# A change to a kernel

A Trainium2 kernel in raw Bass. Each change is traced through the code before it is run; then its result is given, and at the end why.

## The inputs

From the reference program:

~~~python
kernel_name = 'mk_seq_postln_d1_jaxref_r8_22b81a'
_drawn_inputs = setup_inputs
def setup_inputs(seed: int=0):
    np.random.seed(seed)
    _w = jnp.asarray
    def _L0_attn_setup():
        import jax, jax.numpy as jnp
        import numpy as np
        DIM = 512
        N_HEADS = 32
        N_KV_HEADS = 8
        HEAD_DIM = DIM // N_HEADS
        N_REP = N_HEADS // N_KV_HEADS
        ROPE_BASE = 500000.0
        B, S = (2, 256)
        def _rope_cos_sin(seq_len, head_dim):
            inv_freq = 1.0 / ROPE_BASE ** (jnp.arange(0, head_dim, 2, dtype=jnp.float32) / head_dim)
            t = jnp.arange(seq_len, dtype=jnp.float32)
            freqs = jnp.outer(t, inv_freq)
            return (jnp.cos(freqs), jnp.sin(freqs))
        def _apply_rope(x, cos, sin):
            half = x.shape[-1] // 2
            x1, x2 = (x[..., :half], x[..., half:])
            return jnp.concatenate([x1 * cos - x2 * sin, x2 * cos + x1 * sin], axis=-1)
        key = jax.random.key(seed)
        k1, k2, k3 = jax.random.split(key, 3)
        x = jax.random.normal(k1, (B, S, DIM), dtype=jnp.float32)
        qkv_out = (N_HEADS + 2 * N_KV_HEADS) * HEAD_DIM
        w_qkv = jax.random.normal(k2, (qkv_out, DIM), dtype=jnp.float32) * DIM ** (-0.5)
        w_o = jax.random.normal(k3, (DIM, DIM), dtype=jnp.float32) * DIM ** (-0.5)
        return {'x': x, 'w_qkv': w_qkv, 'w_o': w_o}
    _L0_attn_in = _L0_attn_setup()
    def _L0_ffn_setup():
        import jax, jax.numpy as jnp
        import numpy as np
        B, S, D, O, E, R = (4, 256, 512, 512, 8, 16)
        SCALING = 32.0 / 16.0
        MAX_THRESHOLD = 0.125
        key = jax.random.key(seed)
        ks = jax.random.split(key, 8)
        return {'x': jax.random.normal(ks[0], (B, S, D), jnp.float32), 'W_base': jax.random.normal(ks[1], (O, D), jnp.float32) * (1.0 / np.sqrt(D)), 'b_base': jax.random.normal(ks[2], (O,), jnp.float32) * 0.02, 'W_gate': jax.random.normal(ks[3], (E, D), jnp.float32) * (1.0 / np.sqrt(D)), 'W_thr': jax.random.normal(ks[4], (D,), jnp.float32) * (1.0 / np.sqrt(D)), 'b_thr': jax.random.normal(ks[5], (1,), jnp.float32) * 0.02, 'A_w': jax.random.normal(ks[6], (E, R, D), jnp.float32) * (1.0 / np.sqrt(D)), 'B_w': jax.random.normal(ks[7], (E, O, R), jnp.float32) * (1.0 / np.sqrt(R))}
    _L0_ffn_in = _L0_ffn_setup()
    _d = {'L0_attn_x': _L0_attn_in['x'], 'L0_attn_w_qkv': _L0_attn_in['w_qkv'], 'L0_attn_w_o': _L0_attn_in['w_o'], 'L0_ffn_W_base': _L0_ffn_in['W_base'], 'L0_ffn_b_base': _L0_ffn_in['b_base'], 'L0_ffn_W_gate': _L0_ffn_in['W_gate'], 'L0_ffn_W_thr': _L0_ffn_in['W_thr'], 'L0_ffn_b_thr': _L0_ffn_in['b_thr'], 'L0_ffn_A_w': _L0_ffn_in['A_w'], 'L0_ffn_B_w': _L0_ffn_in['B_w']}
    _x0 = _d['L0_attn_x']
    _d['L0_attn_x'] = jax.random.normal(jax.random.fold_in(jax.random.key(seed), 1), (4, 256, 512), dtype=_x0.dtype)
    del _x0
    return _d
def setup_inputs(seed=0):
    import zlib
    import numpy as np
    out = dict(_drawn_inputs(seed))
    spreads = {}
    factors = {'L0_ffn_b_base': 5.53}
    for name, (base, spread) in spreads.items():
        noise = np.random.default_rng([zlib.crc32(name.encode()), seed]).standard_normal(out[name].shape)
        drawn = base * np.exp(spread * noise) if base else spread * noise
        out[name] = jnp.asarray(drawn.astype(out[name].dtype))
    for name, factor in factors.items():
        out[name] = (out[name] * factor).astype(out[name].dtype)
    return out
~~~

## The kernel

This version passes the check below. Parts that the changes do not touch are left out, as marked.

~~~python
from contextlib import ExitStack
import math
import concourse.bass as bass
from concourse import mybir
F32 = mybir.dt.float32
F32R = mybir.dt.float32r
BF16 = mybir.dt.bfloat16
F16 = mybir.dt.float16
ALU = mybir.AluOpType
ACT = mybir.ActivationFunctionType
AX = mybir.AxisListType
P = 128
B, S, D = 4, 256, 512
NT = S // P
KC = D // P
G, R, DH = 8, 4, 16
H = G * R
QK = (R + 1) * P
QKV = QK + G * DH
E, LR = 8, 16
AG = E * LR + E + 2
EPS = 1e-5
SCALING = 2.0
MAX_THRESHOLD = 0.125
SCALE = 1.0 / math.sqrt(DH)
Q_PARTS = (0, 1, 0, 1, 2, 0)
K_PARTS = (0, 0, 1, 1, 0, 2)
ROWS = 16 * len(Q_PARTS)
PAIRS = G // 2
QUAD = 2 * DH
UNITS = B * G
PCOLS = R * S + R * P
MASKED = -1e37
WARM_UP = 56
WAIT_WARM = 130
PROBS = 3
KEEP = 24
GROUP = 2
GROUPS = G // GROUP
V_RING = 3
LAG_ST, LAG_PV = 4, 5
STEPS = UNITS + LAG_PV
PLAN = {
# ... lines 44 to 55 left out
SPLIT_STEP = {(1, 0): 2, (1, 1): 3, (1, 2): 5, (2, 0): 8, (2, 1): 9, (2, 2): 11, (3, 0): 14, (3, 1): 15, (3, 2): 19}
FILL_STEP = {1: 5, 2: 11, 3: 20}
CHUNK_STEP = (1, 2, 4, 5, 6, 7, 8, 10, 11, 12)
KINDS = {"q": "qkv", "w": "wo", "y": "yT", "a": "adapt", "f": "ffn", "h": "hT"}
X_TOK_STEP = (11, 20, 28, 33)
def build(nc, xT, x, wqkv, wo, wb, ag, bw, bbase, bthr, tab, out):
    ctx = ExitStack()
    with ctx:
        def sb(name, shape, dt):
            return ctx.enter_context(nc.sbuf_tensor(name, shape, dt))
        def sem(name):
            return ctx.enter_context(nc.semaphore(name))
        raw = sb("raw", [P, 3 * QKV], F32)
        s_buf, y_buf = (raw[:, i * NT * D:(i + 1) * NT * D].rearrange("p (t d) -> p t d", t=NT) for i in range(2))
        h_w = raw[:, 2 * NT * D:2 * NT * D + NT * E * LR].rearrange("p (t n) -> p t n", t=NT)
# ... lines 71 to 98 left out
        mean_var = sb("mean_var", [P, NT, 2], F32)
        var_eps = sb("var_eps", [P, NT], F32)
        rstd = sb("rstd", [P, NT], F32)
# ... lines 102 to 112 left out
        late_hT = [spare_hi[:, 2 * KC * S + i * S:2 * KC * S + (i + 1) * S].rearrange("p (t q) -> p t q", t=NT)
                   for i in range(2)]
        ident = sb("ident", [P, P], F32)
# ... lines 116 to 120 left out
        half = sb("half", [P, NT], F32)
        score = [ctx.enter_context(nc.psum_tensor(f"score{i}", [P, 512], F32)) for i in range(2)]
        st = [ctx.enter_context(nc.psum_tensor(f"st{i}", [P, 512], F32)) for i in range(2)]
        o_ps = ctx.enter_context(nc.psum_tensor("o_ps", [P, 512], F32))
        accs = [ctx.enter_context(nc.psum_tensor(f"acc{i}", [P, 512], F32)) for i in range(2)]
        turn_ps = ctx.enter_context(nc.psum_tensor("turn", [P, 512], F32))
        raw_in = [sem(f"raw_in{i}") for i in range(3)]
        raw_hi = sem("raw_hi")
        raw_lo = sem("raw_lo")
        first_in = [sem(f"first_in{i}") for i in range(4)]
        xT_in, x_in, small_in, tab_in = sem("xT_in"), sem("x_in"), sem("small_in"), sem("tab_in")
        xT_hi_done, xT_lo_done = sem("xT_hi_done"), sem("xT_lo_done")
        consts, ones = sem("consts"), sem("ones")
        acc_full, acc_free, h_copied = sem("acc_full"), sem("acc_free"), sem("h_copied")
        turn_full, turn_free = sem("turn_full"), sem("turn_free")
        swap_done, rope_done, rest_done = sem("swap_done"), sem("rope_done"), sem("rest_done")
        v_step = sem("v_step")
        part_done = [sem(f"part_done{i}") for i in range(3)]
        aug_in = [sem(f"aug_in{i}") for i in range(2)]
        max_in = [sem(f"max_in{i}") for i in range(2)]
        score_full, score_free = sem("score_full"), sem("score_free")
        st_full, exp_done, masked = sem("st_full"), sem("exp_done"), sem("masked")
        pv_done, o_read, attn_done, attn_hi, attn_lo = sem("pv_done"), sem("o_read"), sem("attn_done"), sem("attn_hi"), sem("attn_lo")
        turn_hi = sem("turn_hi")
        stat_done, rstd_done, ln_done, yb_done = sem("stat_done"), sem("rstd_done"), sem("ln_done"), sem("yb_done")
        gate_act, gate_dve, hw_done = sem("gate_act"), sem("gate_dve"), sem("hw_done")
        dve_chain, pool_chain = sem("dve_chain"), sem("pool_chain")
        stored = [sem(f"stored{i}") for i in range(NT)]
        def s_of(b):
            return late_s if b % 2 else s_buf
        def y_of(b):
            return late_y if b % 2 else y_buf
        def yT_of(b):
            return late_yT if b % 2 else (yT_hi, yT_lo)
        def hT_of(b):
            return late_hT if b % 2 else (hT_hi, hT_lo)
        LN, EVAC = ("wo", "ffn"), ("qkv", "wo", "ffn")
        ACC, TURN = ("qkv", "wo", "adapt", "ffn"), ("max", "yT", "hT")
        def pieces(j, late):
            found = []
            for word in PLAN.get(j, "|").split("|")[late].split():
                name, _, q = word.partition(".")
                found.append(((KINDS[name[0]], int(name[1]), int(name[2])), int(q) if q else None))
            return found
        def turns(j, late):
            now = [task for task, q in pieces(j, late) if q is None]
            if not late and j % GROUP == 0 and 0 < j <= UNITS:
                now.insert(0, ("max", (j - 1) // G, (j // GROUP - 1) % GROUPS))
            return now
        def dense_of(j):
            return [task for late in (False, True) for task, q in pieces(j, late) if q == 3]
# ... lines 172 to 174 left out
        def nth(task, kinds):
            return sum(t[0] in kinds for t in order[:order.index(task)])
# ... lines 177 to 184 left out
        def bank(task):
            return banks[task]
        def last_user(task):
            users = [t for t in begun if banks[t] is banks[task]]
            i = users.index(task)
            return users[i - 1] if i else None
# ... lines 191 to 199 left out
        def held(n):
            if n < first_chunks:
                place = (raw[:, 0:2 * S], raw[:, 2 * S:4 * S], raw[:, 4 * S:8 * S], x_tok[:, :, :].rearrange("p t d -> p (t d)"))[n]
                return place.rearrange("p (k n) -> p k n", n=S)
            return raw[:, slot(n) * QKV:slot(n) * QKV + chunks[n][1]]
        def slot(n):
            return (n - first_chunks) % 3
        def landed(n):
            return first_in[n] if n < first_chunks else raw_in[slot(n)]
        def arrived(n):
            return 16 if n < first_chunks else 16 * ((n - first_chunks) // 3 + 1)
        def turned_pair(n):
            if n == 0 or n > 2:
                return swapped[:, :], roped_cos[:, :]
            return prob[:, n - 1, 0:2 * S], prob[:, n - 1, 2 * S:4 * S]
        chunk_step = {n: CHUNK_STEP[n - first_chunks] for n in range(first_chunks, len(chunks))}
        first_step = {b: min(j for j in PLAN if f"q{b}0.0" in PLAN[j]) for b in (2, 3)}
        def copies(b):
            return 2 * len(Q_PARTS) * (b // 2 + 1) + (Q_PARTS.count(0) if b % 2 == 0 else 0)
        block = ctx.enter_context(nc.Block())
        @block.sync
        def _(sp):
            def load_chunk(n):
                if n >= first_chunks:
                    sp.wait_ge(raw_lo, max(n - 2, first_chunks))
                sp.dma_start(held(n), chunks[n][0]).then_inc(landed(n), 16)
            def load_xT(b):
                if b:
                    sp.wait_ge(xT_lo_done, b)
                sp.dma_start(xT_raw[:, :, :], xT[b]).then_inc(xT_in, 16)
            def fill_aug(b, kinds):
                i = b % 2
                if b >= 2:
                    sp.wait_ge(st_full, 3 * G * (b - 1))
                for n in kinds:
                    sp.wait_ge(part_done[n], 3 * (b + 1))
                    for s in range(len(Q_PARTS)):
                        if Q_PARTS[s] == n:
# ... lines 238 to 242 left out
            def fill_first(tasks, kinds):
                heads = slice(2 * tasks[0], 2 * tasks[-1] + 2)
                for n in kinds:
                    sp.wait_ge(part_done[n], tasks[-1] + 1)
                    for s in range(len(Q_PARTS)):
                        if Q_PARTS[s] == n:
                            q = q_aug[0][s:ROWS:len(Q_PARTS), :, :].rearrange("p (g r) t -> p g r t", r=R)
                            sp.dma_start(q[:, :, heads, :], part[n][:, heads, :]).then_inc(aug_in[0], 16)
            def fill_max(b, k):
                n = GROUPS * b + k
                sp.wait_ge(turn_free, nth(("max", b, k), TURN) + 1)
                for c in range(2):
                    sp.dma_start(q_aug[b % 2][ROWS + c:ROWS + c + 1, GROUP * R * k:GROUP * R * (k + 1), :],
                                 m_part[c][:, :]).then_inc(max_in[n % 2], 16)
            load_xT(0)
            for n in range(first_chunks):
                load_chunk(n)
            sp.dma_start(tables[:, :, :], tab).then_inc(tab_in, 16)
            load_xT(1)
            sp.dma_start(b_row[:, :], bbase).then_inc(small_in, 16)
            sp.dma_start(b_thr[:, :], bthr).then_inc(small_in, 16)
            fill_first((0,), (0,))
            fill_first((1,), (0,))
            fill_first((0, 1), (1,))
            sp.wait_ge(part_done[0], 3)
            for s in range(len(K_PARTS)):
                if K_PARTS[s] == 0:
                    sp.dma_start(k_aug[0][s:ROWS:len(K_PARTS), :, :], part[0][:, R, :]).then_inc(aug_in[0], 16)
            fill_first((0, 1), (2,))
            def store(b, t):
                sp.wait_ge(ln_done, nth(("ffn", b, t), LN) + 1)
                sp.dma_start(out[b][:, t, :], s_of(b)[:, t, :]).then_inc(stored[t], 16)
            for j in range(STEPS):
                for n in chunk_step:
                    if chunk_step[n] == j + 1:
                        load_chunk(n)
                for b in range(B):
                    if b > 1 and j == max(first_step[b] - 4, 0):
                        load_xT(b)
                    if j == X_TOK_STEP[b]:
                        if b:
                            sp.wait_ge(acc_free, nth(("wo", b - 1, 1), EVAC) + 1)
                        sp.dma_start(x_tok[:, :, :], x[b]).then_inc(x_in, 16)
                for kind, b, t in turns(j, False):
                    if kind == "max":
                        fill_max(b, t)
                for b in range(1, B):
                    if j == FILL_STEP[b]:
                        fill_aug(b, (0,))
                    if j == FILL_STEP[b] + 1:
                        fill_aug(b, (1, 2))
                for kind, b, t in dense_of(j - 2):
                    if kind == "ffn":
                        store(b, t)
            for kind, b, t in dense_of(STEPS - 1) + dense_of(STEPS):
                if kind == "ffn":
                    store(b, t)
            for t in range(NT):
                sp.wait_ge(stored[t], 16 * B)
        @block.tensor
        def _(pe):
            def take(task, kinds, full, free):
                n = nth(task, kinds)
                if n:
                    pe.wait_ge(free, n)
            def three(dst, a_hi, a_lo, b_hi, b_lo, first, last):
                pe.matmul(dst, a_hi, b_hi, start=first, stop=False)
                pe.matmul(dst, a_hi, b_lo, start=False, stop=False)
                return pe.matmul(dst, a_lo, b_hi, start=False, stop=last)
            def bank_free(task):
                owner = last_user(task)
                if owner is None:
                    if task in tail:
                        pe.wait_ge(score_free, 3 * UNITS)
                elif owner[0] == "adapt":
                    pe.wait_ge(h_copied, owner[1] + 1)
                else:
                    pe.wait_ge(acc_free, nth(owner, EVAC) + 1)
            def dense_quarter(task, q):
                kind, b, t = task
# ... lines 323 to 346 left out
                elif kind == "adapt":
                    tt = q // 2
                    pe.wait_ge(turn_free, nth(("yT", b, tt), TURN) + 1)
                    for k in (2 * (q % 2), 2 * (q % 2) + 1):
                        if b == 0 and q == 0:
# ... lines 352 to 354 left out
                else:
# ... lines 356 to 363 left out
                    else:
                        if q == 0:
                            pe.wait_ge(turn_free, nth(("yT", b, t), TURN) + 1)
                        last = three(acc[:, :], yT_of(b)[0][:, t, q, :], yT_of(b)[1][:, t, q, :], wb_hi[:, q, :], wb_lo[:, q, :],
                                     q == 0, False)
                    if kind == "ffn" and q == KC - 1 and b < B - 1:
                        pe.wait_ge(turn_free, nth(("hT", b, t), TURN) + 1)
                        last = three(acc[:, :], hT_of(b)[0][:, t, :], hT_of(b)[1][:, t, :], bw_hi[:, :], bw_lo[:, :], False, True)
                if q == 3 and not (kind == "ffn" and b == B - 1):
                    last.then_inc(acc_full, 1)
            def adapters(t):
                pe.wait_ge(turn_free, nth(("hT", B - 1, t), TURN) + 1)
                three(bank(("ffn", B - 1, t))[:, :], late_hT[0][:, t, :], late_hT[1][:, t, :], bw_hi[:, :], bw_lo[:, :],
                      False, True).then_inc(acc_full, 1)
# ... lines 378 to 428 left out
                        last = pe.matmul(o_ps[QUAD * r:QUAD * (r + 1), odd * S + kb * P:(odd + 1) * S],
                                         v_one[:, b % V_RING, kb, g, :], (late if kb else early)[:, r, :],
                                         start=(not odd and kb == 0), stop=True, skip_group_check=True)
                last.then_inc(pv_done, 1)
            def max_turn(b, k):
                take(("max", b, k), TURN, turn_full, turn_free)
                pe.wait_ge(score_free, 3 * GROUP * (GROUPS * b + k + 1))
                pe.transpose(turn_ps[0:NT * GROUP * R, 0:P], neg_max[:, (GROUPS * b + k) % 2, :, :].rearrange("p h t -> p (h t)"),
                             ident[:, :]).then_inc(turn_full, 1)
            def turn_rows(task, src, ready, count):
                take(task, TURN, turn_full, turn_free)
                pe.wait_ge(ready, count)
                for k in range(KC):
                    last = pe.transpose(turn_ps[:, k * P:(k + 1) * P], src[:, k * P:(k + 1) * P], ident[:, :])
                last.then_inc(turn_full, 1)
            def turn(task):
                kind, b, t = task
                if kind == "max":
                    max_turn(b, t)
                if kind == "yT":
                    turn_rows(task, y_of(b)[:, t, :], ln_done, nth(("wo", b, t), LN) + 1)
                if kind == "hT":
                    take(task, TURN, turn_full, turn_free)
                    pe.wait_ge(hw_done, b + 1)
                    pe.transpose(turn_ps[:, 0:P], h_w[:, t, :], ident[:, :]).then_inc(turn_full, 1)
            def keep_warm(task):
                bank_free(task)
                for _ in range(KEEP):
                    pe.matmul(bank(task)[:, 0:P], ident_b[:, :], ident_b[:, :], start=True, stop=True)
            def dense(j, late):
                for task, q in pieces(j, late):
                    if q is None:
                        turn(task)
                    else:
                        dense_quarter(task, q)
            pe.wait_ge(consts, 2)
            for _ in range(WARM_UP):
                pe.matmul(score[0][:, 0:P], ident_b[:, :], ident_b[:, :], start=True, stop=True)
            for i in range(3):
                for q in range(4):
                    dense_quarter(("qkv", 0, i), q)
            for _ in range(WAIT_WARM):
                pe.matmul(score[1][:, 0:P], ident_b[:, :], ident_b[:, :], start=True, stop=True)
            for j in range(STEPS):
                first, second, third = j < UNITS, 0 <= j - LAG_ST < UNITS, 0 <= j - LAG_PV < UNITS
                if second:
                    scores_t(j - LAG_ST, 0)
# ... lines 476 to 496 left out
        def _(act):
            def high(n):
                act.wait_ge(landed(n), arrived(n))
                _, _, hi, _, scale = chunks[n]
                act.activation(hi, held(n), ACT.Copy, scale=scale).then_inc(raw_hi, 1)
            def x_high(b):
                act.wait_ge(xT_in, 16 * (b + 1))
                if b:
                    act.wait_ge(acc_full, nth(("qkv", b - 1, 2), ACC) + 1)
                act.activation(xT_hi[:, :, :], xT_raw[:, :, :], ACT.Copy).then_inc(xT_hi_done, 1)
            def qkv(b, i):
                acc = bank(("qkv", b, i))
# ... lines 509 to 513 left out
                swapped = turned_pair(n)[0]
                act.activation(swapped[0:64, 0:w], acc[64:128, 0:w], ACT.Copy).then_inc(swap_done, 1)
                act.activation(swapped[64:128, 0:w], acc[0:64, 0:w], ACT.Copy).then_inc(swap_done, 1)
                if i == 2:
                    if b >= V_RING:
# ... lines 519 to 521 left out
                    act.activation(v_one[:, b % V_RING, :, :, 0:DH].rearrange("p t g d -> p (t g) d"),
                                   acc[:, S:2 * S].rearrange("p (n d) -> p n d", d=DH), ACT.Copy).then_inc(v_step, 1)
            def exps(u, n):
                i = u % PROBS
                if u >= PROBS and n == 0:
                    act.wait_ge(pv_done, u - PROBS + 1)
                use = 3 * u + n
                act.wait_ge(st_full, use + 1)
                act.activation(prob[:, i, n * 512:(n + 1) * 512], st[use % 2][:, :], ACT.Exp, scale=SCALE).then_inc(exp_done, 1)
            def attn_high(n):
                b, pair = divmod(n, PAIRS)
                act.wait_ge(attn_done, n + 1)
                if b >= 2 and pair == 0:
                    act.wait_ge(acc_full, nth(("wo", b - 2, NT - 1), ACC) + 1)
                act.activation(aT_hi[:, b % 2, pair, :], attn[:, n % 2, :], ACT.Copy).then_inc(attn_hi, 1)
            def turned(task):
                kind, b, t = task
                act.wait_ge(turn_full, nth(task, TURN) + 1)
                if b >= 2:
                    act.wait_ge(acc_full, nth(("ffn", b - 2, t), ACC) + 1)
                act.activation(yT_of(b)[0][:, t, :, :].rearrange("p k q -> p (k q)"), turn_ps[:, :], ACT.Copy).then_inc(turn_hi, 1)
            def h_turned(task):
                kind, b, t = task
                act.wait_ge(turn_full, nth(task, TURN) + 1)
                if b >= 2:
                    act.wait_ge(acc_full, nth(("ffn", b - 2, t), ACC) + 1)
                act.activation(hT_of(b)[0][:, t, :], turn_ps[:, 0:P], ACT.Copy).then_inc(turn_hi, 1)
            def adapt(task):
                kind, b, t = task
                act.wait_ge(acc_full, nth(task, ACC) + 1)
                if b:
                    act.wait_ge(hw_done, b)
                act.activation(h_raw[:, :, :], bank(task)[:, :].rearrange("p (t n) -> p t n", t=NT)[:, :, 0:AG],
                               ACT.Copy).then_inc(h_copied, 1)
            def normalize(n, src, dst, t):
                act.wait_ge(rstd_done, n + 1)
                act.activation(dst, src, ACT.Identity, bias=shift[:, t:t + 1],
                               scale=rstd[:, t:t + 1]).then_inc(ln_done, 1)
            def turn(task):
                if task[0] == "yT":
                    turned(task)
                if task[0] == "hT":
                    h_turned(task)
            def gate(b):
                act.wait_ge(gate_dve, b + 1)
                if b == 0:
                    act.wait_ge(consts, 4)
                for t in range(NT):
                    act.activation(gate_e[:, t, :], h_raw[:, t, E * LR:E * LR + E], ACT.Exp, bias=neg_top[:, t:t + 1],
                                   accum_out=gate_c[:, 0, t:t + 1]).then_inc(gate_act, 1)
                act.activation(gate_c[:, 1, :], h_raw[:, :, AG - 2], ACT.Exp, scale=-1.0,
                               bias=b_thr[:, 0:1]).then_inc(gate_act, 1)
            def tiles_of(i):
                return slice(2 * i, min(2 * i + 2, R + 1))
            def split_first(b, i):
                act.wait_ge(rope_done, 3 * b + i + 1)
                if b:
                    act.wait_ge(aug_in[(b - 1) % 2], 16 * copies(b - 1))
                act.activation(part[0][:, tiles_of(i), :], qk[:, tiles_of(i), :], ACT.Copy).then_inc(part_done[0], 1)
            def split_second(b, i):
                act.wait_ge(rest_done, 3 * b + i + 1)
                act.activation(part[1][:, tiles_of(i), :], qk[:, tiles_of(i), :], ACT.Copy).then_inc(part_done[1], 1)
            x_high(0)
            for n in range(first_chunks):
                high(n)
            qkv(0, 0)
            split_first(0, 0)
            qkv(0, 1)
            split_second(0, 0)
            split_first(0, 1)
            qkv(0, 2)
            split_second(0, 1)
            split_first(0, 2)
            split_second(0, 2)
            for n in (1, 2):
                act.wait_ge(part_done[n], 3)
                for s in range(len(K_PARTS)):
                    if K_PARTS[s] == n:
                        act.dma_start(k_aug[0][s:ROWS:len(K_PARTS), :, :], part[n][:, R, :]).then_inc(aug_in[0], 16)
            x_high(1)
            def layer_norm(task):
                kind, b, t = task
                if kind == "wo":
                    normalize(nth(task, LN), s_of(b)[:, t, :], y_of(b)[:, t, :], t)
                if kind == "ffn":
                    normalize(nth(task, LN), y_of(b)[:, t, :], s_of(b)[:, t, :], t)
            for j in range(STEPS):
                second = 0 <= j - LAG_ST < UNITS
                if second:
                    exps(j - LAG_ST, 0)
                    exps(j - LAG_ST, 1)
                for task in dense_of(j - 2):
                    layer_norm(task)
                if second:
                    exps(j - LAG_ST, 2)
                for task in turns(j, False):
                    turn(task)
                for kind, b, t in dense_of(j - 1):
                    if kind == "qkv":
                        qkv(b, t)
                    if kind == "adapt":
                        adapt((kind, b, t))
                if j < STEPS - 1 and 0 <= j - LAG_PV - 1 and (j - LAG_PV - 1) % 2:
                    attn_high((j - LAG_PV - 1) // 2)
                for b in range(1, B):
                    for i in range(3):
                        if SPLIT_STEP[b, i] == j - 1:
                            split_second(b, i)
                for b in range(1, B):
                    for i in range(3):
                        if SPLIT_STEP[b, i] == j:
                            split_first(b, i)
                for kind, b, t in dense_of(j - 1):
                    if kind == "adapt":
                        gate(b)
                if j == STEPS - 1:
                    attn_high((j - LAG_PV) // 2)
                for n in chunk_step:
                    if chunk_step[n] == j:
                        high(n)
                for b in range(2, B):
                    if j == first_step[b] - 2:
                        x_high(b)
            b = B - 1
            turn(("hT", b - 1, 0))
            layer_norm(("wo", b, 0))
            turn(("yT", b, 0))
            turn(("hT", b - 1, 1))
            layer_norm(("wo", b, 1))
            turn(("yT", b, 1))
            layer_norm(("ffn", b - 1, 0))
            adapt(("adapt", b, 0))
            gate(b)
            turn(("hT", b, 0))
            turn(("hT", b, 1))
            layer_norm(("ffn", b - 1, 1))
            layer_norm(("ffn", b, 0))
            layer_norm(("ffn", b, 1))
        @block.vector
        def _(dve):
            links = [0]
            def link(ins):
                links[0] += 1
                ins.then_inc(dve_chain, 1)
                dve.wait_ge(dve_chain, links[0])
            def low(n):
                dve.wait_ge(raw_hi, n + 1)
                _, _, hi, lo, scale = chunks[n]
                dve.scalar_tensor_tensor(lo, held(n), scale, hi.bitcast(F32), ALU.mult,
                                         ALU.subtract).then_inc(raw_lo, 1)
            def x_low(b):
                dve.wait_ge(xT_hi_done, b + 1)
                dve.tensor_tensor(xT_lo[:, :, :], xT_raw[:, :, :], xT_hi[:, :, :].bitcast(F32),
                                  ALU.subtract).then_inc(xT_lo_done, 1)
            def qkv(b, i):
                n = 3 * b + i
                acc = bank(("qkv", b, i))
                dve.wait_ge(acc_full, nth(("qkv", b, i), ACC) + 1)
                if n == 0:
# ... lines 681 to 692 left out
            def maximum(u, i):
                b, g = divmod(u, G)
                n = u // GROUP
                if u % GROUP == 0 and i == 0 and n >= 2:
                    dve.wait_ge(turn_full, nth(("max", (n - 2) // GROUPS, (n - 2) % GROUPS), TURN) + 1)
                t, first, heads = ((0, 0, 4), (1, 0, 2), (1, 2, 2))[i]
                use = 3 * u + i
                dve.wait_ge(score_full, use + 1)
                at = R * (g % GROUP) + first
                dve.tensor_reduce(neg_max[:, n % 2, at:at + heads, t],
                                  score[use % 2][:, :].rearrange("p (h k) -> p h k", h=heads), AX.X, ALU.max,
                                  negate=True).then_inc(score_free, 1)
            def max_parts(b, k):
                n = GROUPS * b + k
                dve.wait_ge(turn_full, nth(("max", b, k), TURN) + 1)
                if n:
                    dve.wait_ge(max_in[(n - 1) % 2], 32 * ((n - 1) // 2 + 1))
                src = turn_ps[0:NT * GROUP * R, 0:P]
                link(dve.tensor_copy(m_part[0][:, :], src))
                dve.tensor_tensor(m_part[1][:, :], src, m_part[0][:, :], ALU.subtract).then_inc(turn_free, 1)
            def normalize(n):
                dve.wait_ge(pv_done, 2 * n + 2)
                dve.transpose(o_turn[:, :, :, :].rearrange("p o k c -> p (o k c)"), o_ps[:, :]).then_inc(o_read, 1)
                dve.wait_ge(o_read, n + 1)
                link(dve.reciprocal(o_inv[:, :, :], o_turn[:, :, :, DH]))
                o_norm = o_turn[:, 0, :, :]
                link(dve.tensor_tensor(o_norm.rearrange("p k (o d) -> p k o d", o=2), o_turn[:, :, :, 0:DH].rearrange("p o k d -> p k o d"),
                                       o_inv[:, :, :].rearrange("p o k -> p k o").unsqueeze(3).broadcast_to(
                                           [P, S // QUAD, 2, DH]), ALU.mult))
                if n >= 2:
                    dve.wait_ge(attn_lo, n - 1)
                dve.transpose(attn[:, n % 2, :], o_norm.rearrange("p k c -> p (k c)")).then_inc(attn_done, 1)
            def turned(task):
                kind, b, t = task
                dve.wait_ge(turn_hi, nth(task, ("yT", "hT")) + 1)
                if kind == "hT":
                    hi, lo, src = hT_of(b)[0][:, t, :], hT_of(b)[1][:, t, :], turn_ps[:, 0:P]
                else:
                    hi, lo = (x_[:, t, :, :].rearrange("p k q -> p (k q)") for x_ in yT_of(b))
                    src = turn_ps[:, :]
                dve.tensor_tensor(lo, src, hi.bitcast(F32), ALU.subtract).then_inc(turn_free, 1)
            def residual(task):
                kind, b, t = task
                dve.wait_ge(acc_full, nth(task, ACC) + 1)
                if nth(task, LN) >= 2:
                    dve.wait_ge(ln_done, nth(task, LN) - 1)
                if kind == "wo":
                    dve.wait_ge(x_in, 16 * (b + 1))
                    if b >= 2:
                        dve.wait_ge(stored[t], 16 * (b - 1))
                    res, dst = x_tok[:, t, :], s_of(b)[:, t, :]
                else:
                    dve.wait_ge(yb_done, NT * b + t + 1)
                    res, dst = s_of(b)[:, t, :], y_of(b)[:, t, :]
                dve.tensor_tensor(dst, bank(task)[:, :], res, ALU.add).then_inc(acc_free, 1)
            def moments(task):
                kind, b, t = task
                dve.wait_ge(acc_free, nth(task, EVAC) + 1)
                link(dve.bn_stats(stats[:, t, :], (s_of(b) if kind == "wo" else y_of(b))[:, t, :]))
                dve.bn_aggr(mean_var[:, t, :], stats[:, t, :]).then_inc(stat_done, 1)
            def chained(ins):
                links[0] += 1
                ins.then_inc(dve_chain, 1)
            def after_chained():
                dve.wait_ge(dve_chain, links[0])
            wide = [P, NT, E]
            def gate_top(b):
                dve.wait_ge(h_copied, b + 1)
                dve.tensor_reduce(neg_top[:, :], h_raw[:, :, E * LR:E * LR + E], AX.X, ALU.max,
                                  negate=True).then_inc(gate_dve, 1)
            def gate_one(b):
                dve.wait_ge(gate_act, 3 * (b + 1))
                chained(dve.tensor_scalar(gate_c[:, 1, :], gate_c[:, 1, :], 1.0, None, ALU.add))
            def gate_inverse(b):
                after_chained()
                link(dve.reciprocal(gate_r[:, :, :], gate_c[:, :, :]))
                dve.tensor_scalar(gate_t[:, :], gate_r[:, 1, :], MAX_THRESHOLD, None, ALU.mult)
                chained(dve.tensor_tensor(gate_w[:, :, :], gate_e[:, :, :],
                                          gate_r[:, 0, :].unsqueeze(2).broadcast_to(wide), ALU.mult))
            def gate_threshold(b):
                after_chained()
                link(dve.tensor_tensor(gate_w[:, :, :], gate_w[:, :, :],
                                       gate_t[:, :].unsqueeze(2).broadcast_to(wide), ALU.subtract))
                chained(dve.tensor_scalar(gate_w[:, :, :], gate_w[:, :, :], 0.0, None, ALU.max))
            def gate_sum(b):
                after_chained()
                link(dve.tensor_reduce(w_sum[:, :], gate_w[:, :, :], AX.X, ALU.add))
                chained(dve.scalar_tensor_tensor(w_sum[:, :], w_sum[:, :], 0.0, w_sum[:, :], ALU.is_equal, ALU.add))
            def gate_weights(b):
                after_chained()
                link(dve.reciprocal(w_inv[:, :], w_sum[:, :]))
                link(dve.tensor_tensor(gate_w[:, :, :], gate_w[:, :, :],
                                       w_inv[:, :].unsqueeze(2).broadcast_to(wide), ALU.mult))
                if b:
                    dve.wait_ge(turn_full, nth(("hT", b - 1, NT - 1), TURN) + 1)
                for t in range(NT):
                    ins = dve.tensor_tensor(h_w[:, t, :].rearrange("p (e r) -> p e r", e=E),
                                            h_raw[:, t, 0:E * LR].rearrange("p (e r) -> p e r", e=E),
                                            gate_w[:, t, :].unsqueeze(2).broadcast_to([P, E, LR]), ALU.mult)
                ins.then_inc(hw_done, 1)
            def turn(task):
                if task[0] == "max":
                    max_parts(task[1], task[2])
                else:
                    turned(task)
            def rotate(i):
                tiles = 2 if i < 2 else 1
                sin = tables[:, 1:2, :].broadcast_to([P, tiles, S])
                swapped = turned_pair(i)[0]
                swap = swapped[:, 0:tiles * S].rearrange("p (i t) -> p i t", i=tiles)
                chained(dve.tensor_tensor(swap, swap, sin, ALU.mult))
            def rotate_add(i):
                tiles = 2 if i < 2 else 1
                swapped, roped_cos = turned_pair(i)
                after_chained()
                dve.tensor_tensor(qk[:, 2 * i:2 * i + tiles, :].rearrange("p i t -> p (i t)"), roped_cos[:, 0:tiles * S],
                                  swapped[:, 0:tiles * S], ALU.add).then_inc(rope_done, 1)
            def split_first(i):
                c = slice(2 * i, min(2 * i + 2, R + 1))
                dve.wait_ge(part_done[0], i + 1)
                dve.tensor_tensor(qk[:, c, :], qk[:, c, :], part[0][:, c, :], ALU.subtract).then_inc(rest_done, 1)
            for i in range(2):
                dve.memset(k_aug[i][ROWS:ROWS + 2, :, :], 1.0).then_inc(ones, 1)
            x_low(0)
            for n in range(first_chunks):
                low(n)
            qkv(0, 0)
            rotate(0)
            rotate_add(0)
            qkv(0, 1)
            rotate(1)
            split_first(0)
            rotate_add(1)
            qkv(0, 2)
            rotate(2)
            split_first(1)
            rotate_add(2)
            split_first(2)
            x_low(1)
            def statistics(task):
                residual(task)
                moments(task)
            for j in range(STEPS):
                first = j < UNITS
                gates = [b for kind, b, t in dense_of(j - 1) if kind == "adapt"]
                if first:
                    maximum(j, 0)
                    maximum(j, 1)
                for task in turns(j, False):
                    if task[0] == "max":
                        turn(task)
                if j >= UNITS and (j - LAG_PV) % 2 and j < STEPS - 1:
                    normalize((j - LAG_PV) // 2)
                for b in gates:
                    gate_top(b)
                for task in dense_of(j - 1):
                    if task[0] in LN:
                        statistics(task)
                for task in turns(j, False):
                    if task[0] == "hT":
                        turn(task)
                if first:
                    maximum(j, 2)
                for task in turns(j, False):
# ... lines 857 to 872 left out
                    normalize((j - LAG_PV) // 2)
                for kind, b, t in dense_of(j - 2):
                    if kind == "adapt":
                        gate_sum(b)
                        gate_weights(b)
            b = B - 1
            gate_sum(b - 1)
            gate_weights(b - 1)
            statistics(("wo", b, 0))
            turn(("hT", b - 1, 0))
            statistics(("wo", b, 1))
            turn(("yT", b, 0))
            turn(("hT", b - 1, 1))
            turn(("yT", b, 1))
            statistics(("ffn", b - 1, 0))
            gate_top(b)
            gate_one(b)
            gate_inverse(b)
            gate_threshold(b)
            gate_sum(b)
            gate_weights(b)
            residual(("ffn", b - 1, 1))
            turn(("hT", b, 0))
            turn(("hT", b, 1))
            moments(("ffn", b - 1, 1))
            statistics(("ffn", b, 0))
            statistics(("ffn", b, 1))
        @block.gpsimd
        def _(pool):
            links = [0]
            def link(ins):
                links[0] += 1
                ins.then_inc(pool_chain, 1)
                pool.wait_ge(pool_chain, links[0])
            link(pool.memset(ident[:, :], 1.0))
            link(pool.memset(mask_b[:, :], 0.0))
            link(pool.memset(ident_b[:, :], 1.0))
            diagonal = dict(compare_op=ALU.is_equal, fill=0.0, base=0, pattern=[[-1, P]], channel_multiplier=1)
            pool.affine_select(out=ident[:, :], in_=ident[:, :], **diagonal).then_inc(consts, 1)
            pool.affine_select(out=ident_b[:, :], in_=ident_b[:, :], **diagonal).then_inc(consts, 1)
            pool.affine_select(out=mask_b[:, :], in_=mask_b[:, :], compare_op=ALU.is_ge, fill=MASKED, base=0,
                               pattern=[[-1, P]], channel_multiplier=1).then_inc(consts, 1)
            pool.memset(half[:, :], -0.5)
            pool.memset(v_one[:, :, :, :, :], 1.0).then_inc(consts, 1)
            pool.wait_ge(small_in, 32)
            pool.tensor_scalar(b_thr[:, :], b_thr[:, :], -1.0, 0.0, ALU.mult, ALU.add).then_inc(consts, 1)
            def qkv(b, i):
                n = 3 * b + i
                tiles = 2 if i < 2 else 1
# ... lines 922 to 929 left out
                pool.tensor_tensor(qk[:, 2 * i:2 * i + tiles, :].rearrange("p i t -> p (i t)"), roped_cos[:, 0:w],
                                   swapped[:, 0:w], ALU.add).then_inc(rope_done, 1)
            def split_first(b, i):
                c = slice(2 * i, min(2 * i + 2, R + 1))
                pool.wait_ge(part_done[0], 3 * b + i + 1)
                pool.tensor_tensor(qk[:, c, :], qk[:, c, :], part[0][:, c, :], ALU.subtract).then_inc(rest_done, 1)
            def split_second(b, i):
                c = slice(2 * i, min(2 * i + 2, R + 1))
                pool.wait_ge(part_done[1], 3 * b + i + 1)
                pool.wait_ge(rest_done, 3 * b + i + 1)
                pool.tensor_tensor(part[2][:, c, :], qk[:, c, :], part[1][:, c, :], ALU.subtract).then_inc(part_done[2], 1)
            def mask(u):
                i = u % PROBS
                for c, width in ((0, S), (R * S, P)):
                    pool.wait_ge(exp_done, 3 * u + (3 if c else 2))
                    v = prob[:, i, c:c + R * width].rearrange("p (r q) -> p r q", r=R)[:, :, 0:P]
                    pool.affine_select(out=v, in_=v, compare_op=ALU.is_ge, fill=0.0, base=0,
                                       pattern=[[0, R], [1, P]], channel_multiplier=-1).then_inc(masked, 1)
            def attn_low(n):
                b, pair = divmod(n, PAIRS)
                pool.wait_ge(attn_hi, n + 1)
                pool.tensor_tensor(aT_lo[:, b % 2, pair, :], attn[:, n % 2, :], aT_hi[:, b % 2, pair, :].bitcast(F32),
                                   ALU.subtract).then_inc(attn_lo, 1)
            def inverse_deviation(n, t):
                pool.wait_ge(stat_done, n + 1)
                link(pool.tensor_scalar(var_eps[:, t:t + 1], mean_var[:, t, 1:2], EPS, 0.0, ALU.add, ALU.add))
                link(pool.tensor_tensor(rstd[:, t:t + 1], var_eps[:, t:t + 1], half[:, t:t + 1], ALU.pow))
                pool.tensor_scalar(shift[:, t:t + 1], mean_var[:, t, 0:1], rstd[:, t:t + 1], -1.0, ALU.mult,
                                   ALU.mult).then_inc(rstd_done, 1)
            split_second(0, 0)
            split_second(0, 1)
            split_second(0, 2)
            def add_bias(b, t):
                pool.wait_ge(ln_done, nth(("wo", b, t), LN) + 1)
                pool.tensor_tensor(s_of(b)[:, t, :], y_of(b)[:, t, :], b_row[:, :], ALU.add).then_inc(yb_done, 1)
            for j in range(STEPS):
                if 0 <= j - LAG_ST < UNITS:
# ... lines 967 to 974 left out
                        qkv(b, t)
                for b in range(1, B):
                    for i in range(3):
                        if SPLIT_STEP[b, i] == j - 1:
                            split_second(b, i)
                for b in range(1, B):
                    for i in range(3):
                        if SPLIT_STEP[b, i] == j:
                            split_first(b, i)
                for task in dense_of(j - 1):
                    if task[0] in LN:
                        inverse_deviation(nth(task, LN), task[2])
                if j == STEPS - 1:
                    attn_low((j - LAG_PV) // 2)
            b = B - 1
            for t in range(NT):
                inverse_deviation(nth(("wo", b, t), LN), t)
            add_bias(b, 0)
            inverse_deviation(nth(("ffn", b - 1, 0), LN), 0)
            add_bias(b, 1)
            inverse_deviation(nth(("ffn", b - 1, 1), LN), 1)
            for t in range(NT):
                inverse_deviation(nth(("ffn", b, t), LN), t)
def kernel(L0_attn_x, L0_attn_w_qkv, L0_attn_w_o, L0_ffn_W_base, L0_ffn_b_base, L0_ffn_W_gate, L0_ffn_W_thr,
           L0_ffn_b_thr, L0_ffn_A_w, L0_ffn_B_w):
    import numpy as np
    import concourse.bacc as bacc
    from concourse.bass_utils import run_bass_kernel_spmd
    x = np.asarray(L0_attn_x)
    half_, freq, group = np.meshgrid(np.arange(2), np.arange(DH // 2), np.arange(G), indexing="ij")
    within = half_ * (DH // 2) + freq
    cols = [((R * group + r) * DH + within).ravel() for r in range(R)]
    cols += [(H * DH + group * DH + within).ravel(), np.arange(H * DH + G * DH, H * DH + 2 * G * DH)]
    cols = np.concatenate(cols)
    def chunked(w):
        return np.ascontiguousarray(w.T.reshape(KC, P, w.shape[0]).transpose(1, 0, 2))
    a_w = np.asarray(L0_ffn_A_w).reshape(E * LR, D)
    adapter = np.concatenate([a_w, np.asarray(L0_ffn_W_gate), np.asarray(L0_ffn_W_thr)[None],
                              np.zeros((1, D), np.float32)])
    quad, odd, dim = np.meshgrid(np.arange(R), np.arange(2), np.arange(DH), indexing="ij")
    rows = np.concatenate([((R * (2 * pair + odd) + quad) * DH + dim).ravel() for pair in range(PAIRS)])
    inv_freq = (1.0 / 500000.0 ** (np.arange(0, DH, 2, dtype=np.float32) / np.float32(DH))).astype(np.float32)
    angle = np.outer(np.arange(S, dtype=np.float32), inv_freq).astype(np.float32)
    cos, sin = np.cos(angle), np.sin(angle)
    f = freq.ravel()
    sign = np.where(half_.ravel() == 0, -1.0, 1.0).astype(np.float32)
    tab = np.stack([cos[:, f].T, sin[:, f].T * sign[:, None]], axis=1).astype(np.float32)
    arrays = {
        "xT": np.ascontiguousarray(x.reshape(B, S, KC, P).transpose(0, 3, 2, 1)),
        "x": np.ascontiguousarray(x),
        "wqkv": chunked(np.asarray(L0_attn_w_qkv)[cols]),
        "wo": chunked(np.asarray(L0_attn_w_o)[:, rows]),
        "wb": chunked(np.asarray(L0_ffn_W_base)),
        "ag": chunked(adapter).reshape(P, KC * AG),
        "bw": np.ascontiguousarray(np.asarray(L0_ffn_B_w).transpose(0, 2, 1).reshape(E * LR, D)),
        "bbase": np.ascontiguousarray(np.broadcast_to(np.asarray(L0_ffn_b_base), (P, D))),
        "bthr": np.ascontiguousarray(np.broadcast_to(np.asarray(L0_ffn_b_thr), (P, 1))),
        "tab": np.ascontiguousarray(tab),
    }
    nc = bacc.Bacc("TRN2", target_bir_lowering=False, num_devices=1)
    aps = {n: nc.dram_tensor(f"in_{n}", a.shape, mybir.dt.from_np(a.dtype), kind="ExternalInput").ap()
           for n, a in arrays.items()}
    out = nc.dram_tensor("out", (B, S, D), F32, kind="ExternalOutput").ap()
    by_row = "b (t p) d -> b p t d"
    build(nc, aps["xT"], aps["x"].rearrange(by_row, p=P), aps["wqkv"], aps["wo"], aps["wb"], aps["ag"], aps["bw"],
          aps["bbase"], aps["bthr"], aps["tab"], out.rearrange(by_row, p=P))
    r = run_bass_kernel_spmd(nc, [{f"in_{n}": a for n, a in arrays.items()}], core_ids=[0])
    return r.results[0]["out"]
~~~

## The check

Each version is built for the chip and then run in the instruction-level simulator with its race detector on. The run must end, and the outputs must be finite and agree with the reference within bounds. A version can fail by a data race, a semaphore race, a deadlock, NaN or inf, wrong values, a read of memory that it has not written, or a refusal by the build. The simulator fills memory that was never written with NaN and refuses most reads of bytes that still belong to an earlier tile.

## Change 1, to the kernel above

~~~diff
--- before.py
+++ after.py
@@ -144,6 +144,7 @@
         turn_hi = sem("turn_hi")
         stat_done, rstd_done, ln_done, yb_done = sem("stat_done"), sem("rstd_done"), sem("ln_done"), sem("yb_done")
         gate_act, gate_dve, hw_done = sem("gate_act"), sem("gate_dve"), sem("hw_done")
+        var_done, last_done = sem("var_done"), sem("last_done")
         dve_chain, pool_chain = sem("dve_chain"), sem("pool_chain")
         stored = [sem(f"stored{i}") for i in range(NT)]
         def s_of(b):
@@ -295,10 +296,12 @@
                     if kind == "ffn":
                         store(b, t)
             for kind, b, t in dense_of(STEPS - 1) + dense_of(STEPS):
-                if kind == "ffn":
+                if kind == "ffn" and (b, t) != (B - 1, 1):
                     store(b, t)
-            for t in range(NT):
-                sp.wait_ge(stored[t], 16 * B)
+            sp.wait_ge(last_done, 1)
+            sp.dma_start(out[B - 1][:, 1, 0:S], s_of(B - 1)[:, 1, 0:S]).then_inc(stored[1], 16)
+            sp.wait_ge(stored[0], 16 * B)
+            sp.wait_ge(stored[1], 16 * (B + 1))
         @block.tensor
         def _(pe):
             def take(task, kinds, full, free):
@@ -447,10 +450,12 @@
                     max_turn(b, t)
                 if kind == "yT":
                     turn_rows(task, y_of(b)[:, t, :], ln_done, nth(("wo", b, t), LN) + 1)
-                if kind == "hT":
+                if kind == "hT" and (b, t) != (B - 1, 1):
                     take(task, TURN, turn_full, turn_free)
                     pe.wait_ge(hw_done, b + 1)
                     pe.transpose(turn_ps[:, 0:P], h_w[:, t, :], ident[:, :]).then_inc(turn_full, 1)
+                if kind == "hT" and (b, t) == (B - 1, 1):
+                    pe.transpose(turn_ps[:, P:2 * P], h_w[:, t, :], ident[:, :]).then_inc(turn_full, 1)
             def keep_warm(task):
                 bank_free(task)
                 for _ in range(KEEP):
@@ -605,6 +610,9 @@
                     normalize(nth(task, LN), s_of(b)[:, t, :], y_of(b)[:, t, :], t)
                 if kind == "ffn":
                     normalize(nth(task, LN), y_of(b)[:, t, :], s_of(b)[:, t, :], t)
+            def last_h_turned():
+                act.wait_ge(turn_full, nth(("hT", B - 1, 1), TURN) + 1)
+                act.activation(late_hT[0][:, :, :].rearrange("p t q -> p (t q)"), turn_ps[:, 0:2 * P], ACT.Copy).then_inc(turn_hi, 2)
             for j in range(STEPS):
                 second = 0 <= j - LAG_ST < UNITS
                 if second:
@@ -649,14 +657,14 @@
             turn(("hT", b - 1, 1))
             layer_norm(("wo", b, 1))
             turn(("yT", b, 1))
-            layer_norm(("ffn", b - 1, 0))
             adapt(("adapt", b, 0))
             gate(b)
-            turn(("hT", b, 0))
-            turn(("hT", b, 1))
+            layer_norm(("ffn", b - 1, 0))
+            last_h_turned()
             layer_norm(("ffn", b - 1, 1))
             layer_norm(("ffn", b, 0))
-            layer_norm(("ffn", b, 1))
+            act.wait_ge(last_done, 2)
+            act.dma_start(out[b][:, 1, S:D], s_of(b)[:, 1, S:D]).then_inc(stored[1], 16)
         @block.vector
         def _(dve):
             links = [0]
@@ -832,6 +840,20 @@
             def statistics(task):
                 residual(task)
                 moments(task)
+            def last_h_low():
+                dve.wait_ge(turn_hi, nth(("hT", B - 1, 1), ("yT", "hT")) + 1)
+                hi, lo = (x_[:, :, :].rearrange("p t q -> p (t q)") for x_ in late_hT)
+                dve.tensor_tensor(lo, turn_ps[:, 0:2 * P], hi.bitcast(F32), ALU.subtract).then_inc(turn_free, 2)
+            def variance(task):
+                n, t = nth(task, LN), task[2]
+                dve.wait_ge(stat_done, n + 1)
+                dve.tensor_scalar(var_eps[:, t:t + 1], mean_var[:, t, 1:2], EPS, 0.0, ALU.add, ALU.add).then_inc(var_done, 1)
+            def last_normalize(task):
+                kind, b, t = task
+                dve.wait_ge(rstd_done, nth(task, LN) + 1)
+                for c in (slice(0, S), slice(S, D)):
+                    dve.tensor_scalar(s_of(b)[:, t, c], y_of(b)[:, t, c], mean_var[:, t, 0:1], rstd[:, t:t + 1], ALU.subtract,
+                                      ALU.mult).then_inc(last_done, 1)
             for j in range(STEPS):
                 first = j < UNITS
                 gates = [b for kind, b, t in dense_of(j - 1) if kind == "adapt"]
@@ -891,12 +913,12 @@
             gate_threshold(b)
             gate_sum(b)
             gate_weights(b)
-            residual(("ffn", b - 1, 1))
-            turn(("hT", b, 0))
-            turn(("hT", b, 1))
-            moments(("ffn", b - 1, 1))
+            statistics(("ffn", b - 1, 1))
+            last_h_low()
             statistics(("ffn", b, 0))
             statistics(("ffn", b, 1))
+            variance(("ffn", b, 1))
+            last_normalize(("ffn", b, 1))
         @block.gpsimd
         def _(pool):
             links = [0]
@@ -993,8 +1015,9 @@
             inverse_deviation(nth(("ffn", b - 1, 0), LN), 0)
             add_bias(b, 1)
             inverse_deviation(nth(("ffn", b - 1, 1), LN), 1)
-            for t in range(NT):
-                inverse_deviation(nth(("ffn", b, t), LN), t)
+            inverse_deviation(nth(("ffn", b, 0), LN), 0)
+            pool.wait_ge(var_done, 1)
+            pool.tensor_tensor(rstd[:, 1:2], var_eps[:, 1:2], half[:, 1:2], ALU.pow).then_inc(rstd_done, 1)
 def kernel(L0_attn_x, L0_attn_w_qkv, L0_attn_w_o, L0_ffn_W_base, L0_ffn_b_base, L0_ffn_W_gate, L0_ffn_W_thr,
            L0_ffn_b_thr, L0_ffn_A_w, L0_ffn_B_w):
     import numpy as np
~~~

### Trace

1. The diff, in order.
   - Two semaphores are added: `var_done`, `last_done`.
   - SP: the last store (b 3, t 1) becomes a half store of columns 0:256 after `last_done` 1. The final waits become `stored[0]` 64 and `stored[1]` 80.
   - PE: the `hT` turn of (3, 1) goes to `turn_ps[:, 128:256]` and has no waits.
   - ACT: `last_h_turned` copies 256 columns and adds 2 to `turn_hi`. `layer_norm(("ffn", 2, 0))` moves behind `gate(b)`, the last layer norm goes, and ACT issues the other half store.
   - DVE: `last_h_low`, `variance` and `last_normalize` are added, and the `ffn` (2, 1) moments move ahead of the turn.
   - Pool: the last `inverse_deviation` becomes one `pow` on `rstd[:, 1:2]` after `var_done` 1.

2. Stores. S=256 and D=512, so `0:S` and `S:D` tile the row with no overlap. `stored[1]` receives 16 from each of b 0, 1, 2, then 16 from SP and 16 from ACT: 80 = 16*(B+1). Can the final wait pass while a store is in flight? 80 is the whole supply, so no subset meets it. The other wait, `stored[t], 16 * (b - 1)`, asks 32 at b 3 in `residual(("wo", 3, 1))`. The new stores follow that residual through a long chain, so they cannot meet it early.

3. The PE turn with its waits removed. Removed are `take` (a `turn_free` wait) and `hw_done` 4. The (3, 0) turn still has both: the previous turn evacuated, and `hw_done` 4. `hw_done` is attached to the t=1 multiply, the last of the pair, so it covers `h_w[:, 1, :]`. The second transpose comes later on PE and writes 128:256 of the same bank. Does it destroy the first? The Trainium skill's PSUM page says that a first-flag clears written bits and not data, so columns 0:128 keep their values. `turn_rows` packs four such transposes in the same bank.

4. Bank collision in `turn_ps`. The old `take` kept PE off the bank while ACT and DVE read h (3, 0). Does someone now read between the two transposes? `last_h_turned` waits for `turn_full` at nth(hT 3,1)+1, which needs both transposes; `last_h_low` waits for `turn_hi`, which follows ACT's read. The earlier readers, of yT (3, 1), are closed by the `turn_free` wait of the first transpose. All three engines take turns.

5. Counts. There are eight yT and eight hT tasks. `turn_hi` stands at 14 before the last pair, jumps to 16, and `last_h_low` waits for 15+1=16. `turn_free` likewise rises by 2, and `adapters(0)` and `adapters(1)` wait for m+1 and m+2, both met at once. The skill overview says that compute semaphores increment by 1. `then_inc(…, 2)` is therefore a point where the builder could object; no printed line shows a compute increment of 2, and no printed rule shows a refusal.

6. Could PE wait between the two turns? If `adapters(0)` stood between them, it would wait for a `turn_free` that needs the second transpose. The PE tail is left out, so this stays unproved. The printed DVE tail used to turn (3, 0) and (3, 1) together, and `adapters` is a separate function from the dense quarters; no printed line puts it between.

7. `late_hT` reuse. `h_turned` had a wait for `acc_full` of `ffn` (1, t), whose matmuls read `late_hT`. `last_h_turned` has none. ACT has just run `adapt(("adapt", 3, 0))`, which waits for a later `acc_full` count, so those matmuls are finished. DVE's residuals have waited for later counts too. Each half is [P, 2, 128] over 256 contiguous columns, so "p t q -> p (t q)" is legal and matches `turn_ps[:, 0:256]`: t 0 then t 1.

8. The moved ACT layer norm. `adapt` waits for `acc_full`, and `gate` for `gate_dve` 4. DVE reaches `gate_top(b)` after `statistics(("ffn", 2, 0))`, which needs `ln_done` 11, from `wo` (3, 0), so no cycle arises there. Then `ffn` (2, 0) supplies `ln_done` 13. `statistics(("ffn", 2, 1))` needs 12, `ffn` (3, 0) needs 13, and `ffn` (3, 1) needs 14, which `layer_norm(("ffn", 2, 1))` gives after `last_h_turned`. DVE does `last_h_low` without waiting for 14. The order on both queues closes. `layer_norm(("ffn", 2, 1))` needs `rstd_done` 14, from statistics now issued before the turn.

9. `variance`. n=15, so it waits for `stat_done` 16, the sixteenth `moments`: the same-engine read after write of `mean_var` is fenced. `var_eps[:, 1:2]` was last written and read by Pool at n=13; that chain ended in `rstd_done` 14, ACT's normalize, `ln_done` 14, and DVE's residual wait. The overwrite is ordered.

10. Pool `pow`. `var_done` 1 orders the read of `var_eps`. The write to `rstd[:, 1:2]` must follow ACT's read at n=13; `ln_done` 14, then DVE, then `var_done` supply that. `rstd_done` reaches 15 with the `shift` of n=14 and 16 with `pow`, both on Pool's queue, so the DVE wait of 16 means both. `half` was memset at the start.

11. `last_normalize`. It computes (y − mean) * rstd, which equals the old rstd*y + shift. Both pointer scalars are fp32 [P, 1] in SBUF. `late_y` is fenced by `acc_free` in `moments`. The destination `late_s[:, 1, :]` was last read by that same residual, which the fence shows finished; the bias write by Pool preceded it by `yb_done`. The stores of b 1 from it were awaited in step 2. `last_done` 1 covers the first half for SP and 2 both halves for ACT.

12. Who still expects a sixteenth `ln_done`? Only `store(3, 1)` asked for it, and the new condition skips it; `store(3, 0)` asks for 15, which `ffn` (3, 0) supplies.

13. Weighing. The riskiest new access is the unguarded second transpose into `turn_ps`; the first turn's waits and the `turn_full` count in `last_h_turned` close it. What remains is the unprinted PE tail and the increment of 2. The forecast is a pass.

Verdict before the run: it passes the check (chance of passing: 84 in 100).

### Result

The version passed the check. It also gave the right result on a Trainium2 chip.

## Why change 1 passed

A near version failed with a semaphore race:

~~~text
SemaphoreRace: DVE (I-3749) increments semaphore 146:ln_done from 15 to 16 and is not ordered after SP (I-220)'s wait for it >= 15, which can be met by Activation (I-2954) (incremented it to 15) and also by this update: on hardware the wait may pass after either.
~~~

From that version to this one:

~~~diff
--- before.py
+++ after.py
@@ -145,5 +145,5 @@
         stat_done, rstd_done, ln_done, yb_done = sem("stat_done"), sem("rstd_done"), sem("ln_done"), sem("yb_done")
         gate_act, gate_dve, hw_done = sem("gate_act"), sem("gate_dve"), sem("hw_done")
-        var_done = sem("var_done")
+        var_done, last_done = sem("var_done"), sem("last_done")
         dve_chain, pool_chain = sem("dve_chain"), sem("pool_chain")
         stored = [sem(f"stored{i}") for i in range(NT)]
@@ -297,8 +297,10 @@
                         store(b, t)
             for kind, b, t in dense_of(STEPS - 1) + dense_of(STEPS):
-                if kind == "ffn":
+                if kind == "ffn" and (b, t) != (B - 1, 1):
                     store(b, t)
-            for t in range(NT):
-                sp.wait_ge(stored[t], 16 * B)
+            sp.wait_ge(last_done, 1)
+            sp.dma_start(out[B - 1][:, 1, 0:S], s_of(B - 1)[:, 1, 0:S]).then_inc(stored[1], 16)
+            sp.wait_ge(stored[0], 16 * B)
+            sp.wait_ge(stored[1], 16 * (B + 1))
         @block.tensor
         def _(pe):
@@ -662,4 +664,6 @@
             layer_norm(("ffn", b - 1, 1))
             layer_norm(("ffn", b, 0))
+            act.wait_ge(last_done, 2)
+            act.dma_start(out[b][:, 1, S:D], s_of(b)[:, 1, S:D]).then_inc(stored[1], 16)
         @block.vector
         def _(dve):
@@ -848,6 +852,7 @@
                 kind, b, t = task
                 dve.wait_ge(rstd_done, nth(task, LN) + 1)
-                dve.tensor_scalar(s_of(b)[:, t, :], y_of(b)[:, t, :], mean_var[:, t, 0:1], rstd[:, t:t + 1], ALU.subtract,
-                                  ALU.mult).then_inc(ln_done, 1)
+                for c in (slice(0, S), slice(S, D)):
+                    dve.tensor_scalar(s_of(b)[:, t, c], y_of(b)[:, t, c], mean_var[:, t, 0:1], rstd[:, t:t + 1], ALU.subtract,
+                                      ALU.mult).then_inc(last_done, 1)
             for j in range(STEPS):
                 first = j < UNITS
~~~

The place where it could most easily have broken is the last layer norm, which moves from ACT to DVE. In the near version DVE's `tensor_scalar` ended in `.then_inc(ln_done, 1)`, so two engines raised one semaphore. The message names the pair: DVE (I-3749) takes `ln_done` from 15 to 16, and SP (I-220) waits for 15, meant for ACT's (I-2954) increment. That wait fits `store(b, t)` for `ffn` (3, 0): nth is 14, so it asks for 15. Nothing orders DVE's increment after SP's wait or after ACT's increment to 15, so the count alone does not say whose work is done. That rule is the message's.

In this version `last_normalize` raises `last_done`, so all 15 `ln_done` increments come from ACT's `normalize`, in queue order. `last_done` has one producer: 1 means columns 0:256 are written, 2 means both halves. SP waits for 1, ACT for 2, before their half stores. In the original kernel ACT's `normalize` alone raised `ln_done`.

The two half stores both add 16 to `stored[1]`, but the final wait asks for `16 * (B + 1)` = 80, the whole supply, and so cannot pass on part of it.

The trace in hindsight. Step 12, with step 11, decided it: no `ln_done` wait needs a sixteenth increment, and `last_done` carries the new order. Step 12 did not say why the new semaphore is needed, namely that `ln_done` would otherwise have two producers whose last increments are unordered.

Step 7 is loose: that `last_h_turned` "has none" of the `acc_full` waits is right, but its cover through `adapt` rests on task order in left-out lines, as does step 6. Step 8's "`ffn` (3, 0) needs 13" and its neighbours recount correctly: nth 12, 13, 14 and 15 less 1 give 11, 12, 13 and 14. It states "`statistics(("ffn", 2, 1))` needs 12" as the residual's `ln_done` wait, and "`ffn` (2, 0) supplies `ln_done` 13"; both agree.

The pass settles step 5's doubt over `then_inc(turn_hi, 2)` and step 6's over a deadlock.

To carry over. When a tail operation moves to another engine, check whether its increment gives a semaphore a second producer while a wait for the count just below may still be pending and the increment is not ordered after those that the wait counts; a separate semaphore per producer closes that.
